# A change to a kernel

A Trainium2 kernel in Tile for eight cores. Each change is traced through the code before it is run; then its result is given, and at the end why.

## The inputs

From the reference program:

~~~python
kernel_name = 'mk_hybrid_d1_jaxref_r8_6378d1'
~~~

The reference program's inputs, by name, type and shape, before any split over the cores:

~~~text
L0_attn_a_x: bfloat16 [2, 1024, 512]
L0_attn_a_bv_q: bfloat16 [4, 128]
L0_attn_a_bv_k: bfloat16 [4, 128]
L0_attn_a_bv_v: bfloat16 [4, 128]
L0_attn_b_Wqkv: bfloat16 [512, 544]
L0_attn_b_Wo: bfloat16 [512, 512]
L0_ffn_weight: bfloat16 [512, 512]
L0_ffn_bias: bfloat16 [512]
L0_ffn_gate_w: bfloat16 [8, 512]
L0_ffn_in_channel_scale: bfloat16 [8, 512]
L0_ffn_out_channel_scale: bfloat16 [8, 512]
~~~

## The kernel

This version passes the check below. Parts that the changes do not touch are left out, as marked.

~~~python
import numpy as np
import ml_dtypes
import concourse.bass as bass
from concourse import mybir
BF = mybir.dt.bfloat16
F32 = mybir.dt.float32
I32 = mybir.dt.int32
AF = mybir.ActivationFunctionType
OP = mybir.AluOpType
AX = mybir.AxisListType
EPS = 1e-5
NEG = -1e30
QLIM2 = 225.0
KLIM2 = 16.0
GROUPS = [list(range(8))]
def input_shard_spec():
    return {"L0_attn_a_x": ("core_a", None, None)}
def _tables():
# ... lines 19 to 22 left out
        for ii in range(32):
            own[pid, 4 * ii + j, ii] = 1.0
        for r in range(32):
            for p in range(128):
                jj, ii = p // 32, p % 32
                if 4 * ii + jj > 4 * r + j:
                    for g in range(4):
                        own[pid, 32 * g + r, 32 + p] = NEG
                if p > 4 * r + j:
                    own[pid, r, 160 + p] = NEG
        kk = np.arange(512)
        kpos = 128 * (kk // 128) + 4 * (kk % 32) + (kk % 128) // 32
        qpos = 4 * np.arange(128) + j
        own[pid, :, 288:800] = np.where(kpos[None, :] > qpos[:, None], NEG, 0.0)
    com = np.zeros((128, 260 + 1024 + 2048 + 1024), np.float32)
    com[:, 0:128] = np.eye(128)
    rr = np.zeros((128, 4, 32))
    for p in range(128):
        rr[p, :, p % 32] = 1.0
    com[:, 128:256] = rr.reshape(128, 128)
    for p in range(128):
        if p % 32 < 16:
            com[p, 256 + p // 32] = 1.0
    kc = np.zeros((128, 8, 128))
    qc = np.zeros((128, 2, 8, 128))
    sm = np.zeros((128, 8, 128))
    slopes = np.array([2.0 ** (-0.25 * (h + 1)) for h in range(32)], np.float64).astype(np.float32)
    hi = slopes.astype(bf).astype(np.float32)
    lo = (slopes - hi).astype(bf).astype(np.float32)
    p = np.arange(128)
    klo = 4 * (p % 32) + p // 32
    for g in range(4):
        b = 32 * g + 16
        for kb in range(8):
            kc[b + 0, kb] = 128 * kb
            kc[b + 1, kb] = 128 * kb
            kc[b + 2, kb] = klo
            kc[b + 3, kb] = klo
            kc[b + 4, kb] = 1.0
            kc[b + 5, kb] = 1.0
        for m in range(8):
            h = 4 * m + g
            qc[b + 0, :, m] = hi[h]
            qc[b + 1, :, m] = lo[h]
            qc[b + 2, :, m] = hi[h]
            qc[b + 3, :, m] = lo[h]
            for hf in range(2):
                qc[b + 4, hf, m] = -slopes[h] * 4 * (128 * hf + np.arange(128))
            sm[h, m, b + 5] = 1.0
    com[:, 260:1284] = kc.reshape(128, 1024)
    com[:, 1284:3332] = qc.reshape(128, 2048)
    com[:, 3332:4356] = sm.reshape(128, 1024)
    return own.astype(bf), com.astype(bf)
def kernel(tc, ins, outs):
    nc = tc.nc
    own_np, com_np = _tables()
    own_d = nc.inline_tensor(own_np, name="own_tab")
    com_d = nc.inline_tensor(com_np, name="com_tab")
    idf_np = np.zeros((128, 130), np.float32)
    idf_np[:, 0:128] = np.eye(128)
    idf_np[:, 128] = (np.arange(128) % 32) < 16
    idf_np[:, 129] = 0.25 * idf_np[:, 128]
    idf_d = nc.inline_tensor(idf_np, name="idf_tab")
    x_in = ins["L0_attn_a_x"]
    with tc.sbuf_pool(name="sb", bufs=1) as sb, tc.sbuf_pool(name="wk", bufs=2) as wk, tc.sbuf_pool(
        name="pp", bufs=6
    ) as pp, tc.psum_pool(name="psc", bufs=2) as psc, tc.psum_pool(name="pav", bufs=2) as pav, tc.psum_pool(
        name="pgen", bufs=2
    ) as pgen:
        pidg = nc.gpsimd.partition_id()
        own = sb.tile([128, 800], BF, name="own")
        nc.gpsimd.dma_start(out=own[:], in_=own_d[bass.ds(pidg, 1)].squeeze(0))
        b4g = nc.gpsimd.snap((pidg // 4) * 4)
# ... lines 96 to 101 stand in the diff
        nc.sync.dma_start(out=x[:, 0:1], in_=xr[:, 0:1])
        nc.scalar.dma_start(out=x[:, 1:2], in_=xr[:, 1:2])
        nc.sync.dma_start(out=x[:, 2:4], in_=xr[:, 2:4])
        nc.scalar.dma_start(out=com[:, 0:260], in_=com_d[:, 0:260])
        idf = sb.tile([128, 130], F32, name="idf")
        bvr = sb.tile([4, 3, 128], BF, name="bvr")
        for i, k in enumerate("qkv"):
            nc.sync.dma_start(out=bvr[:, i], in_=ins["L0_attn_a_bv_" + k][:, :])
# ... lines 110 to 127 stand in the diff
        bib = sb.tile([128, 512], BF, name="bib")
        nc.sync.dma_start(out=bib[:], in_=ins["L0_ffn_bias"][:].partition_broadcast(128))
        ident = com[:, 0:128]
        RM = com[:, 128:256].rearrange("p (a b) -> p a b", a=4)
        gsel = com[:, 256:260]
        KC = com[:, 260:1284].rearrange("p (k c) -> p k c", k=8)
        QC = com[:, 1284:3332].rearrange("p (f m q) -> p f m q", f=2, m=8)
        SELM = com[0:32, 3332:4356].rearrange("p (m c) -> p m c", m=8)
        SEL = own[:, 0:32]
        LB = own[:, 32:160]
        LA = own[:, 160:288]
        MASKN = own[:, 288:800]
        nhalf = sb.tile([128, 8], F32, name="nhalf")
        nc.gpsimd.memset(nhalf[:], -0.5)
        onesb = sb.tile([128, 128], BF, name="onesb")
        nc.vector.memset(onesb[:], 1.0)
        ones512 = sb.tile([128, 128], BF, name="ones512")
        nc.vector.memset(ones512[:], 1.0 / 512.0)
        onesf = sb.tile([128, 1], F32, name="onesf")
        nc.vector.memset(onesf[:], 1.0)
        wqp = sb.tile([128, 4, 32, 32], BF, name="wqp")
        wkv = sb.tile([128, 4, 4, 32], BF, name="wkv")
        kvc = sb.tile([128, 4, 32], BF, name="kvc")
        rmask = idf[:, 128:129]
# ... lines 152 to 157 stand in the diff
        kT = sb.tile([128, 4, 8, 128], BF, name="kT")
        qT = sb.tile([128, 4, 2, 128], BF, name="qT")
        xqT = sb.tile([128, 4, 2, 128], BF, name="xqT")
        ab = sb.tile([4, 3], F32, name="ab")
        bsg = sb.tile([4, 3, 128], F32, name="bsg")
        cT = sb.tile([128, 3, 4], F32, name="cT")
        def binds():
            for i in range(3):
                nc.vector.tensor_reduce(ab[:, i : i + 1], bvr[:, i], axis=AX.X, op=OP.add, apply_absolute_value=True)
            nc.vector.tensor_scalar(ab[:], ab[:], 1.0 / 128.0, None, op0=OP.mult)
            nc.vector.tensor_scalar(bsg[:], bvr[:], 0.0, 2.0, op0=OP.is_ge, op1=OP.mult)
            nc.vector.tensor_scalar(bsg[:], bsg[:], -1.0, None, op0=OP.add)
            for i in range(3):
                nc.vector.tensor_scalar(bsg[:, i], bsg[:, i], ab[:, i : i + 1], None, op0=OP.mult)
            pt = gen([128, 3, 4])
            for i in range(3):
                nc.tensor.transpose(pt[:, i], bsg[:, i], idf[0:4, 0:4])
# ... lines 175 to 208 stand in the diff
                    qT[:, h, hf].rearrange("p (t i) -> p t i", t=4), own_cols, cT[:, 0, h : h + 1], None, op0=OP.mult
                )
            pr = gen([128, 4, 4, 32])
            for t in range(4):
                kb = 4 * hf + t
# ... lines 214 to 224 stand in the diff
                info = []
                for z in range(2):
                    kb = kb2 + z
                    q0 = max(0, 32 * (kb - 4 * hf))
                    n = 128 - q0
                    diag = kb >= 4 * hf
                    pv = ps[:, z, 0 : 4 * n].rearrange("p (h q) -> p h q", h=4)
                    for h in range(4):
                        nc.tensor.matmul(pv[:, h], lhsT=kT[:, h, kb], rhs=qT[:, h, hf, q0:128], start=(h == 0), stop=False, skip_group_check=True)
                    if diag:
                        nc.tensor.matmul(pv[:, :, 0:32], lhsT=LA[0:32], rhs=RM[0:32], start=False, stop=True, skip_group_check=True)
                    info.append((kb, q0, n))
                if info[0][2] == info[1][2]:
                    nc.scalar.activation(P[:], ps[:], AF.Tanh, scale=SC)
                else:
# ... lines 240 to 277 stand in the diff
            for b in range(4):
# ... lines 279 to 306 stand in the diff
            nc.vector.scalar_tensor_tensor(nv[:, 0:1], ss[:, 0:1], ss[:, 0:1], ss[:, 1:2], op0=OP.mult, op1=OP.subtract)
            nc.vector.tensor_scalar(nv[:, 1:2], nv[:, 0:1], -1.0, EPS, op0=OP.mult, op1=OP.add)
# ... lines 309 to 347 stand in the diff
            hT = wk.tile([128, 4, 128], BF, name="hT")
            nc.vector.tensor_tensor(hT[:], xc[:], pi[:], op=OP.mult)
            po = gen([128, 4, 128], name="po")
            if natural:
                nc.tensor.matmul(po[:].rearrange("p a b -> p (a b)"), lhsT=rT[:, 1], rhs=ocs[:], start=True, stop=True)
            else:
                for b in range(4):
# ... lines 355 to 360 stand in the diff
                    nc.tensor.matmul(pmn[:].rearrange("p a b -> p (a b)"), lhsT=hT[:, b], rhs=wbT[:, b], start=(b == 0), stop=(b == 3))
            else:
                for ob in range(4):
                    for b in range(4):
                        nc.tensor.matmul(pmn[:, ob], lhsT=wbT[:, b, 128 * ob : 128 * ob + 128], rhs=hT[:, b], start=(b == 0), stop=(b == 3))
# ... lines 366 to 376 stand in the diff
        KU = sb.tile([128, 8, 128], BF, name="KU")
# ... lines 378 to 394 stand in the diff
            nc.vector.tensor_tensor(k2[:], kn[:], kn[:], op=OP.mult)
# ... lines 396 to 405 stand in the diff
                    for b in range(4):
                        h = 16 * mh + 4 * m
                        w = wqp[:, b, h : h + 4].rearrange("p g c -> p (g c)")
                        nc.tensor.matmul(pq[:, m], lhsT=w, rhs=xT[:, b], start=(b == 0), stop=(b == 3))
# ... lines 410 to 452 stand in the diff
                mx = wk.tile([128, 32, 2], F32, name="mxn")
                for c in range(hf + 1):
                    for h in range(32):
                        m, g = h // 4, h % 4
                        rows = slice(32 * g, 32 * g + 32)
                        pt = psc.tile([128, 2, 512], F32, name="pt", tag="sc")
                        nc.tensor.matmul(
                            pt[:, 0], lhsT=QT[rows, hf, m], rhs=KU[rows, 4 * c : 4 * c + 4].rearrange("p k q -> p (k q)"), start=True, stop=True
                        )
                        if c == hf:
                            sm = wk.tile([128, 512], F32, name="smn")
                            nc.vector.tensor_tensor(sm[:], pt[:, 0], MASKN, op=OP.add)
                            nc.vector.reduce_max(mx[:, h, c : c + 1], sm[:], axis=AX.X)
                        else:
                            nc.vector.reduce_max(mx[:, h, c : c + 1], pt[:, 0], axis=AX.X)
                if hf == 1:
                    nc.vector.tensor_tensor(mx[:, :, 0], mx[:, :, 0], mx[:, :, 1], op=OP.max)
                nm = wk.tile([128, 32], BF, name="nmn")
                nc.vector.tensor_scalar(nm[:], mx[:, :, 0], -1.0, None, op0=OP.mult)
                ptn = gen([32, 128], BF, name="ptn")
                nc.tensor.transpose(ptn[:], nm[:], ident)
                nmT = wk.tile([32, 128], BF, name="nmT")
                nc.vector.tensor_copy(nmT[:], ptn[:])
                for mh in range(2):
                    pmx = gen([128, 4, 128], name="pmx")
                    for m in range(4):
# ... lines 479 to 485 stand in the diff
            for kb in range(4 * hf + 4):
                q0 = max(0, 32 * (kb - 4 * hf))
                items += [(kb, q0, m0, m1) for m0, m1 in ([(0, 4), (4, 8)] if q0 < 64 else [(0, 8)])]
            def scores(it):
                kb, q0, m0, m1 = it
                n = 128 - q0
                w = (m1 - m0) * n
                diag = kb >= 4 * hf
                Ps = []
                for gp in range(2):
# ... lines 496 to 502 stand in the diff
                        for z in range(2):
# ... lines 504 to 514 stand in the diff
                for ma in range(m0, m1, 4):
                    for g in range(4):
                        nc.tensor.matmul(
                            av[ma // 4][32 * g : 32 * g + 32, :, q0:128],
                            lhsT=VA[:, kb],
                            rhs=Ps[g // 2][:, g % 2, (ma - m0) * n : (ma - m0 + 4) * n].rearrange("p (m q) -> p m q", q=n),
                            start=(kb == 0),
                            stop=(kb == last_kb),
                            skip_group_check=True,
# ... lines 524 to 535 stand in the diff
                if mh == 0:
                    nc.vector.tensor_copy(ar[:], av[mh][:])
                else:
                    nc.scalar.copy(ar[:], av[mh][:])
                for m in range(4):
                    nc.tensor.transpose(pT[:, 4 * mh + m].rearrange("p a b -> p (a b)"), ar[:, m], ident)
            rec = wk.tile([128, 8, 4], F32, name="rec")
            nc.vector.reciprocal(rec[:], pT[:, :, :, 16])
            at = wk.tile([128, 8, 4, 16], BF, name="at")
            nc.vector.tensor_tensor(at[:], pT[:, :, :, 0:16], rec[:].unsqueeze(3).to_broadcast([128, 8, 4, 16]), op=OP.mult)
            pa = gen([128, 4, 128], BF, name="pa")
            for b in range(4):
# ... lines 548 to 560 stand in the diff
                (recv,) = cc.sems
                inc = cc.remote_dma_broadcast_einops(EO[hf][:], xo[:].rearrange("p a b -> p (a b)"), remote_sem=recv, repeat="R p f -> S p R f")
                cc.wait_inc(recv, inc, acquire=[EO[hf][:]])
            o = outs[0][:, :, :].rearrange("b (h i j) d -> h i b (j d)", h=2, j=4)
            for b in range(2):
# ... lines 566 to 591 stand in the diff
~~~

## The check

Each version is built for the chip and then run in the instruction-level simulator with its race detector on. The run must end, and the outputs must be finite and agree with the reference within bounds. A version can fail by a data race, a semaphore race, a deadlock, NaN or inf, wrong values, a read of memory that it has not written, or a refusal by the build. The simulator fills memory that was never written with NaN and refuses most reads of bytes that still belong to an earlier tile. Tile gives a tile its slot at its first write; tiles of one tag take their slots in the order in which the code first writes them, while other ready work may be reordered; a deadlock over slots is found when the kernel is built.

## Change 1, to the kernel above

~~~diff
--- before.py
+++ after.py
@@ -96,6 +96,8 @@
         pidv = nc.vector.partition_id()
         b4v = nc.vector.snap((pidv // 4) * 4)
         jv = nc.vector.snap(pidv % 4)
+        pida = nc.scalar.partition_id()
+        b4a = nc.scalar.snap((pida // 4) * 4)
         x = sb.tile([128, 8, 512], BF, name="x")
         com = sb.tile([128, 4356], BF, name="com")
         xr = x_in[0].rearrange("(n p) d -> p n d", p=128)
@@ -110,18 +112,18 @@
         nc.scalar.dma_start(out=idf[:], in_=idf_d[:, :])
         nc.sync.dma_start(out=x[:, 4:6], in_=xr[:, 4:6])
         nc.sync.dma_start(out=x[:, 6:8], in_=xr[:, 6:8])
+        wqr = sb.tile([128, 4, 544], BF, name="wqr")
+        nc.sync.dma_start(out=wqr[:], in_=ins["L0_attn_b_Wqkv"][:, :].rearrange("(n p) d -> p n d", p=128))
         gwr = sb.tile([8, 512], BF, name="gwr")
         nc.sync.dma_start(out=gwr[:], in_=ins["L0_ffn_gate_w"][:, :])
         wraw = sb.tile([128, 4, 512], BF, name="wraw")
         nc.sync.dma_start(out=wraw[:], in_=ins["L0_ffn_weight"][:, :].rearrange("(n p) d -> p n d", p=128))
+        bir = sb.tile([4, 128], BF, name="bir")
+        nc.sync.dma_start(out=bir[:], in_=ins["L0_ffn_bias"][:].rearrange("(b p) -> b p", b=4))
         ics = sb.tile([8, 512], BF, name="ics")
         nc.sync.dma_start(out=ics[:], in_=ins["L0_ffn_in_channel_scale"][:, :])
         ocs = sb.tile([8, 512], BF, name="ocs")
         nc.sync.dma_start(out=ocs[:], in_=ins["L0_ffn_out_channel_scale"][:, :])
-        bir = sb.tile([4, 128], BF, name="bir")
-        nc.sync.dma_start(out=bir[:], in_=ins["L0_ffn_bias"][:].rearrange("(b p) -> b p", b=4))
-        wqr = sb.tile([128, 4, 544], BF, name="wqr")
-        nc.sync.dma_start(out=wqr[:], in_=ins["L0_attn_b_Wqkv"][:, :].rearrange("(n p) d -> p n d", p=128))
         nc.sync.dma_start(out=com[:, 260:4356], in_=com_d[:, 260:4356])
         wo = sb.tile([128, 4, 512], BF, name="wo")
         nc.sync.dma_start(out=wo[:], in_=ins["L0_attn_b_Wo"][:, :].rearrange("(n p) c -> p n c", p=128))
@@ -152,6 +154,12 @@
         kmask = idf[:, 129:130]
         VA = sb.tile([128, 8, 32], BF, name="VA")
         nc.gpsimd.memset(VA[:], 1.0)
+        wz = sb.tile([128, 512], BF, name="wz")
+        nc.vector.memset(wz[:], 0.0)
+        scratch = pav.tile([128, 512], F32, name="scratch", tag="av")
+        def warm(n, src):
+            for _ in range(n):
+                nc.tensor.matmul(scratch[:], lhsT=wz[:, 0:128], rhs=src, start=True, stop=True)
         def gen(shape, dt=F32, name="g"):
             return pgen.tile(shape, dt, name=name, tag="gen")
         xn = sb.tile([128, 8, 512], BF, name="xn")
@@ -175,34 +183,43 @@
             nc.vector.tensor_copy(cT[:], pt[:])
             nc.vector.tensor_tensor(cT[:, 0], cT[:, 0], cT[:, 1], op=OP.mult)
             nc.vector.tensor_scalar(cT[:, 2], cT[:, 2], 0.5, None, op0=OP.mult)
+        SC = 4.0 * 128 ** (-0.5) / 2.0
         def ln0(hf):
+            st = []
             for t2 in range(0, 4, 2):
                 bs = wk.tile([128, 2, 6], F32, name="bs")
                 mv = wk.tile([128, 2, 2], F32, name="mv")
                 for t in range(2):
                     nc.vector.bn_stats(bs[:, t], x[:, 4 * hf + t2 + t])
+                for t in range(2):
                     nc.vector.bn_aggr(mv[:, t], bs[:, t])
                 ve = wk.tile([128, 2], F32, name="ve0")
                 nc.vector.tensor_scalar(ve[:], mv[:, :, 1], EPS, None, op0=OP.add)
                 r = wk.tile([128, 2], F32, name="r0")
                 nc.gpsimd.tensor_tensor(r[:], ve[:], nhalf[:, 0:2], op=OP.pow)
+                st.append((mv, r))
+                yield
+            for t2 in range(0, 4, 2):
+                mv, r = st[t2 // 2]
+                kb = 4 * hf + t2
                 nm = wk.tile([128, 2], F32, name="nm0")
                 nc.vector.scalar_tensor_tensor(nm[:], mv[:, :, 0], -1.0, r[:], op0=OP.mult, op1=OP.mult)
                 for t in range(2):
-                    kb = 4 * hf + t2 + t
-                    if t == 0:
-                        nc.scalar.activation(xn[:, kb], x[:, kb], AF.Identity, scale=r[:, t : t + 1], bias=nm[:, t : t + 1])
+                    if hf == 0:
+                        nc.vector.tensor_scalar(xn[:, kb + t], x[:, kb + t], r[:, t : t + 1], nm[:, t : t + 1], op0=OP.mult, op1=OP.add)
                     else:
-                        nc.vector.tensor_scalar(xn[:, kb], x[:, kb], r[:, t : t + 1], nm[:, t : t + 1], op0=OP.mult, op1=OP.add)
-        def transA(hf):
-            for t2 in range(0, 4, 2):
-                kb = 4 * hf + t2
+                        nc.scalar.activation(xn[:, kb + t], x[:, kb + t], AF.Identity, scale=r[:, t : t + 1], bias=nm[:, t : t + 1])
                 pk = psc.tile([128, 2, 4, 128], BF, name="pk", tag="sc")
                 for t in range(2):
                     for h in range(4):
                         nc.tensor.transpose(pk[:, t, h], xn[:, kb + t, 128 * h : 128 * h + 128], ident)
+                if hf == 0:
+                    warm(2, xn[:, kb + 1])
+                yield
                 nc.scalar.copy(kT[:, :, kb], pk[:, 0])
                 nc.vector.tensor_copy(kT[:, :, kb + 1], pk[:, 1])
+                yield
+        def attnA(hf, res):
             for h in range(4):
                 own_cols = kT[:, h, 4 * hf : 4 * hf + 4].rearrange("p t (i f) -> p t i f", f=4)[:, :, :, bass.ds(jv, 1)].squeeze(3)
                 nc.vector.tensor_scalar(
@@ -214,11 +231,19 @@
                 for h in range(4):
                     nc.tensor.matmul(pr[:, h, t], lhsT=x[:, kb, 128 * h : 128 * h + 128], rhs=SEL, start=(t == 0 and h == 0), stop=True, skip_group_check=True)
             nc.scalar.copy(xqT[:, :, hf], pr[:].rearrange("p h t i -> p h (t i)"))
-        SC = 4.0 * 128 ** (-0.5) / 2.0
-        def attnA(hf):
             acc = pav.tile([128, 4, 128], F32, name="acc", tag="av")
             nkb = 4 * hf + 4
-            first = True
+            first = [True]
+            prev = None
+            def sums(info, P):
+                for z in range(2):
+                    kb, q0, n = info[z]
+                    for h in range(4):
+                        vh = xn[:, kb, 128 * h : 128 * h + 128]
+                        nc.tensor.matmul(acc[:, h, q0:128], lhsT=vh, rhs=onesb[:, 0:n], start=first[0], stop=False, skip_group_check=True)
+                        first[0] = False
+                        nc.tensor.matmul(acc[:, h, q0:128], lhsT=vh, rhs=P[:, z, h * n : h * n + n], start=False, stop=(kb == nkb - 1), skip_group_check=True)
+            yield
             for kb2 in range(0, nkb, 2):
                 ps = psc.tile([128, 2, 512], F32, name="psA", tag="sc")
                 P = pp.tile([128, 2, 512], BF, name="PA", tag="P")
@@ -240,38 +265,42 @@
                     for z in range(2):
                         w = 4 * info[z][2]
                         nc.scalar.activation(P[:, z, 0:w], ps[:, z, 0:w], AF.Tanh, scale=SC)
-                for z in range(2):
-                    kb, q0, n = info[z]
-                    for h in range(4):
-                        vv = xn[:, kb, 128 * h : 128 * h + 128]
-                        nc.tensor.matmul(acc[:, h, q0:128], lhsT=vv, rhs=onesb[:, 0:n], start=first, stop=False, skip_group_check=True)
-                        first = False
-                        nc.tensor.matmul(acc[:, h, q0:128], lhsT=vv, rhs=P[:, z, h * n : h * n + n], start=False, stop=(kb == nkb - 1), skip_group_check=True)
+                if prev is not None:
+                    sums(*prev)
+                prev = (info, P)
+                yield
+            sums(*prev)
             x1 = wk.tile([128, 4, 128], BF, name="x1")
             for h in range(4):
                 nc.vector.scalar_tensor_tensor(x1[:, h], acc[:, h], cT[:, 2, h : h + 1], xqT[:, h, hf], op0=OP.mult, op1=OP.add)
-            return x1
+            res.append(x1)
+            yield
         wbT = sb.tile([128, 4, 512], BF, name="wbT")
-        gw1 = sb.tile([128, 4, 10], BF, name="gw1")
+        gw1 = sb.tile([128, 4, 8], BF, name="gw1")
         biT = sb.tile([128, 4], F32, name="biT")
-        def prep_ffn():
+        wm = sb.tile([128, 544], BF, name="wm")
+        def prep_gate():
             gs = sb.tile([8, 1], F32, name="gs")
-            nc.vector.reduce_sum(gs[:], gwr[:], axis=AX.X)
-            nc.vector.tensor_scalar(gs[:], gs[:], -1.0 / 512.0, None, op0=OP.mult)
             gwc = sb.tile([8, 512], BF, name="gwc")
-            nc.gpsimd.tensor_scalar(gwc[:], gwr[:], gs[:], 0.0, op0=OP.add, op1=OP.add)
-            pg = gen([128, 4, 8], BF)
+            nc.scalar.activation(gwc[:], gwr[:], AF.Copy, scale=-1.0 / 512.0, accum_out=gs[:])
+            nc.scalar.activation(gwc[:], gwr[:], AF.Identity, bias=gs[:])
+            pg = gen([128, 5, 8], BF)
             for b in range(4):
                 nc.tensor.transpose(pg[:, b], gwc[:, 128 * b : 128 * b + 128], ident[0:8, 0:8])
-            nc.vector.tensor_copy(gw1[:, :, 0:8], pg[:])
-            pb = gen([128, 4], BF)
-            nc.tensor.transpose(pb[:], bir[:], ident[0:4, 0:4])
-            nc.vector.tensor_copy(biT[:], pb[:])
+            nc.tensor.transpose(pg[:, 4, 0:4], bir[:], ident[0:4, 0:4])
+            nc.vector.tensor_copy(gw1[:], pg[:, 0:4])
+            nc.vector.tensor_copy(biT[:], pg[:, 4, 0:4])
+            yield
+        def prep_w():
             for hb in range(4):
                 pw = gen([128, 4, 128], BF)
                 for ob in range(4):
                     nc.tensor.transpose(pw[:, ob], wraw[:, ob, 128 * hb : 128 * hb + 128], ident)
                 nc.scalar.activation(wbT[:, hb], pw[:].rearrange("p a b -> p (a b)"), AF.Sign)
+                if hb % 2 == 1:
+                    yield
+        def win(t, c0):
+            return bass.AP(t.tensor, t.offset + c0, [list(t.ap[0]), [16, 16], [1, 32]])
         def prep_qkv():
             pm = gen([128, 512])
             pm2 = gen([128, 32])
@@ -279,28 +308,25 @@
                 nc.tensor.matmul(pm2[:], lhsT=ones512[:], rhs=wqr[:, b, 512:544], start=(b == 0), stop=(b == 3))
             for b in range(4):
                 nc.tensor.matmul(pm[:], lhsT=ones512[:], rhs=wqr[:, b, 0:512], start=(b == 0), stop=(b == 3))
-            wm = sb.tile([128, 544], F32, name="wm")
             nc.scalar.copy(wm[:, 512:544], pm2[:])
             nc.scalar.copy(wm[:, 0:512], pm[:])
+            yield
             nc.gpsimd.tensor_tensor(kvc[:], wqr[:, :, 512:544], wm[:, 512:544].unsqueeze(1).to_broadcast([128, 4, 32]), op=OP.subtract)
             nc.gpsimd.tensor_copy(wkv[:], kvc[:].unsqueeze(2).to_broadcast([128, 4, 4, 32]))
-            def win(t, c0):
-                return bass.AP(t.tensor, t.offset + c0, [list(t.ap[0]), [16, 16], [1, 32]])
-            for mh in range(2):
-                for b in range(4):
-                    nc.gpsimd.tensor_tensor(
-                        wqp[:, b, 16 * mh : 16 * mh + 16], win(wqr[:, b], 256 * mh), win(wm[:], 256 * mh), op=OP.subtract
-                    )
-        def stats(xT, cols, n):
+            yield
+        def prep_win(eng, mh, b):
+            eng.tensor_tensor(wqp[:, b, 16 * mh : 16 * mh + 16], win(wqr[:, b], 256 * mh), win(wm[:], 256 * mh), op=OP.subtract)
+        def stats(xT, cols, n, wn):
+            st = gen([128, 18], name="st")
+            for b in range(4):
+                nc.tensor.matmul(st[:, 0:1], lhsT=xT[:, b], rhs=ones512[:, 0:1], start=(b == 0), stop=(b == 3))
+            for b in range(4):
+                nc.tensor.matmul(st[:, 2 : 2 + n], lhsT=xT[:, b], rhs=cols(b), start=(b == 0), stop=(b == 3))
             sq = wk.tile([128, 4, 128], BF, name="sq")
             nc.vector.tensor_tensor(sq[:], xT[:], xT[:], op=OP.mult)
-            st = gen([128, 18], name="st")
-            for b in range(4):
-                nc.tensor.matmul(st[:, 2 : 2 + n], lhsT=xT[:, b], rhs=cols(b), start=(b == 0), stop=(b == 3))
-            for b in range(4):
-                nc.tensor.matmul(st[:, 0:1], lhsT=xT[:, b], rhs=ones512[:, 0:1], start=(b == 0), stop=(b == 3))
             for b in range(4):
                 nc.tensor.matmul(st[:, 1:2], lhsT=sq[:, b], rhs=ones512[:, 0:1], start=(b == 0), stop=(b == 3))
+            warm(wn, sq[:].rearrange("p a b -> p (a b)"))
             ss = wk.tile([128, 18], F32, name="ss")
             nc.vector.tensor_copy(ss[:, 0 : 2 + n], st[:, 0 : 2 + n])
             nv = wk.tile([128, 2], F32, name="nv")
@@ -309,39 +335,44 @@
             r = wk.tile([128, 1], F32, name="r")
             nc.gpsimd.tensor_tensor(r[:], nv[:, 1:2], nhalf[:, 0:1], op=OP.pow)
             return ss, r
-        def ffn(xT, natural):
-            ss, r = stats(xT, lambda b: gw1[:, b, 0:8], 8)
-            mx = wk.tile([128, 2], F32, name="mx")
-            nc.vector.reduce_max(mx[:, 0:1], ss[:, 2:10], axis=AX.X)
+        def ffn(xT, natural, res, wn=0):
+            pm = gen([128, 128], name="pm")
+            for b in range(4):
+                nc.tensor.matmul(pm[:], lhsT=ones512[:], rhs=xT[:, b], start=(b == 0), stop=(b == 3))
+            pms = wk.tile([128, 128], F32, name="pms")
+            nc.scalar.copy(pms[:], pm[:])
+            ss, r = stats(xT, lambda b: gw1[:, b], 8, wn)
+            yield
+            mx = wk.tile([128, 1], F32, name="mx")
+            nc.vector.reduce_max(mx[:], ss[:, 2:10], axis=AX.X)
             sd = wk.tile([128, 8], F32, name="sd")
-            nc.vector.tensor_scalar(sd[:], ss[:, 2:10], mx[:, 0:1], None, op0=OP.subtract)
+            nc.vector.tensor_scalar(sd[:], ss[:, 2:10], mx[:], None, op0=OP.subtract)
             e = wk.tile([128, 8], F32, name="e")
             sm = wk.tile([128, 2], F32, name="sm")
             nc.scalar.activation(e[:], sd[:], AF.Exp, scale=r[:], accum_out=sm[:, 0:1])
-            nc.vector.reciprocal(sm[:, 1:2], sm[:, 0:1])
-            rt = wk.tile([128, 2, 8], BF, name="rt")
-            nc.vector.tensor_scalar(rt[:, 0], e[:], sm[:, 1:2], None, op0=OP.mult)
-            nc.vector.tensor_scalar(rt[:, 1], e[:], sm[:, 1:2], r[:], op0=OP.mult, op1=OP.mult)
-            pm = gen([128, 128], name="pm")
-            for b in range(4):
-                nc.tensor.matmul(pm[:], lhsT=ones512[:], rhs=xT[:, b], start=(b == 0), stop=(b == 3))
             xc = wk.tile([128, 4, 128], BF, name="xc")
-            nc.vector.tensor_tensor(xc[:], xT[:], pm[:].unsqueeze(1).to_broadcast([128, 4, 128]), op=OP.subtract)
+            nc.vector.tensor_tensor(xc[:], xT[:], pms[:].unsqueeze(1).to_broadcast([128, 4, 128]), op=OP.subtract)
             if natural:
                 px = gen([128, 4, 128], BF, name="px")
                 for b in range(4):
                     nc.tensor.transpose(px[:, b], xT[:, b], ident)
                 xpb = wk.tile([128, 512], BF, name="xpb")
                 nc.vector.tensor_tensor(xpb[:], px[:].rearrange("p a b -> p (a b)"), bib[:], op=OP.add)
-            else:
-                xpb = wk.tile([128, 4, 128], BF, name="xpbT")
-                for b in range(4):
-                    nc.gpsimd.tensor_scalar(xpb[:, b], xT[:, b], 1.0, biT[:, b : b + 1], op0=OP.mult, op1=OP.add)
+            yield
+            nc.vector.reciprocal(sm[:, 1:2], sm[:, 0:1])
+            rt = wk.tile([128, 2, 8], BF, name="rt")
+            nc.vector.tensor_scalar(rt[:, 0], e[:], sm[:, 1:2], None, op0=OP.mult)
+            nc.vector.tensor_scalar(rt[:, 1], e[:], sm[:, 1:2], r[:], op0=OP.mult, op1=OP.mult)
             prt = gen([8, 2, 128], BF, name="prt")
             for z in range(2):
                 nc.tensor.transpose(prt[:, z], rt[:, z], ident)
             rT = wk.tile([8, 2, 128], BF, name="rT")
             nc.vector.tensor_copy(rT[:], prt[:])
+            yield
+            if not natural:
+                xpb = wk.tile([128, 4, 128], BF, name="xpbT")
+                for b in range(4):
+                    nc.gpsimd.tensor_scalar(xpb[:, b], xT[:, b], 1.0, biT[:, b : b + 1], op0=OP.mult, op1=OP.add)
             pi = gen([128, 4, 128], name="pi")
             for b in range(4):
                 nc.tensor.matmul(pi[:, b], lhsT=ics[:, 128 * b : 128 * b + 128], rhs=rT[:, 0], start=True, stop=True)
@@ -355,6 +386,7 @@
                     nc.tensor.matmul(po[:, b], lhsT=ocs[:, 128 * b : 128 * b + 128], rhs=rT[:, 1], start=True, stop=True)
             osc = wk.tile([128, 4, 128], F32, name="osc")
             nc.scalar.copy(osc[:], po[:])
+            yield
             pmn = gen([128, 4, 128], name="pmn")
             if natural:
                 for b in range(4):
@@ -366,11 +398,14 @@
             t = wk.tile([128, 4, 128], BF, name="t")
             nc.vector.tensor_tensor(t[:], pmn[:], osc[:], op=OP.mult)
             x2 = wk.tile([128, 4, 128], BF, name="x2n" if natural else "x2")
-            if natural:
-                nc.vector.tensor_tensor(x2[:].rearrange("p a b -> p (a b)"), t[:].rearrange("p a b -> p (a b)"), xpb[:], op=OP.add)
-            else:
-                nc.vector.tensor_tensor(x2[:], t[:], xpb[:], op=OP.add)
-            return x2
+            nc.vector.tensor_tensor(
+                x2[:].rearrange("p a b -> p (a b)"),
+                t[:].rearrange("p a b -> p (a b)"),
+                xpb[:] if natural else xpb[:].rearrange("p a b -> p (a b)"),
+                op=OP.add,
+            )
+            res.append(x2)
+            yield
         QT = sb.tile([128, 2, 8, 128], BF, name="QT")
         KV = [sb.tile([128, 130], BF, name=f"KV{i}") for i in range(2)]
         EV = [sb.tile([128, 8, 130], BF, name=f"EV{i}") for i in range(2)]
@@ -378,17 +413,15 @@
         VT = sb.tile([32, 8, 128], BF, name="VT")
         vv = sb.tile([128, 2, 2], F32, name="vv")
         flag = [sb.tile([1, 1], I32, name=f"flag{i}") for i in range(2)]
-        def qkv(hf, xT):
+        kmax = [None, None]
+        def qkv(hf, xT, wn=0):
             pkv = gen([128, 128], name="pkv")
             for b in range(4):
                 nc.tensor.matmul(pkv[:], lhsT=wkv[:, b].rearrange("p g c -> p (g c)"), rhs=xT[:, b], start=(b == 0), stop=(b == 3))
-            ss, r = stats(xT, lambda b: kvc[:, b, 0:16], 16)
-            prb = gen([128, 128], name="prb")
-            nc.tensor.matmul(prb[:], lhsT=r[:].to_broadcast([128, 128]), rhs=idf[:, 0:128], start=True, stop=True)
-            rb = wk.tile([128, 2, 128], F32, name="rb")
-            nc.scalar.copy(rb[:, 0], prb[:])
-            nc.vector.tensor_tensor(KV[hf][:, 0:128], pkv[:], rb[:, 0], op=OP.mult)
-            nc.scalar.activation(rb[:, 1], prb[:], AF.Copy, scale=rmask)
+            pks = wk.tile([128, 128], F32, name="pks")
+            nc.scalar.copy(pks[:], pkv[:])
+            ss, r = stats(xT, lambda b: kvc[:, b, 0:16], 16, wn)
+            yield
             kn = wk.tile([128, 16], F32, name="kn")
             nc.vector.tensor_scalar(kn[:], ss[:, 2:18], r[:], 0.25, op0=OP.mult, op1=OP.mult)
             k2 = wk.tile([128, 16], F32, name="k2")
@@ -396,10 +429,17 @@
             ks = wk.tile([128, 1], F32, name="ks")
             nc.vector.reduce_sum(ks[:], k2[:], axis=AX.X)
             nc.vector.tensor_copy(KV[hf][:, 128:130], ks[:].to_broadcast([128, 2]))
+            prb = gen([128, 128], name="prb")
+            nc.tensor.matmul(prb[:], lhsT=r[:].to_broadcast([128, 128]), rhs=idf[:, 0:128], start=True, stop=True)
+            rb = wk.tile([128, 2, 128], F32, name="rb")
+            nc.scalar.copy(rb[:, 0], prb[:])
+            nc.scalar.activation(rb[:, 1], prb[:], AF.Copy, scale=rmask)
+            nc.vector.tensor_tensor(KV[hf][:, 0:128], pks[:], rb[:, 0], op=OP.mult)
             with tc.collective(replica_groups=GROUPS, shared_outs=[EV[hf][:]], sems=1) as cc:
                 (recv,) = cc.sems
                 inc = cc.remote_dma_broadcast_einops(EV[hf][:], KV[hf][:], remote_sem=recv, repeat="R p f -> S p R f")
                 cc.wait_inc(recv, inc, acquire=[EV[hf][:]])
+            yield
             for mh in range(2):
                 pq = gen([128, 4, 128], name="pq")
                 for m in range(4):
@@ -410,43 +450,45 @@
                 ms = slice(4 * mh, 4 * mh + 4)
                 nc.vector.tensor_tensor(QT[:, hf, ms], pq[:], rb[:, 1].unsqueeze(1).to_broadcast([128, 4, 128]), op=OP.mult)
                 nc.vector.tensor_tensor(QT[:, hf, ms], QT[:, hf, ms], QC[:, hf, ms], op=OP.add)
+                yield
             q2 = wk.tile([128, 8, 128], BF, name="q2")
             if hf == 0:
                 nc.scalar.activation(q2[:], QT[:, hf], AF.Square)
             else:
                 nc.gpsimd.tensor_tensor(q2[:], QT[:, hf], QT[:, hf], op=OP.mult)
+            yield
+            src = EV[hf][:, bass.ds(b4v, 4), 0:128].rearrange("p j (k i) -> p k j i", k=4)
+            ks4 = slice(4 * hf, 4 * hf + 4)
+            for k in range(4):
+                nc.vector.scalar_tensor_tensor(
+                    KU[:, 4 * hf + k].rearrange("p (j i) -> p j i", j=4), src[:, k], kmask, KC[:, 4 * hf + k].rearrange("p (j i) -> p j i", j=4),
+                    op0=OP.mult, op1=OP.add,
+                )
+            km = wk.tile([128, 1], F32, name="km")
+            nc.vector.reduce_max(km[:], EV[hf][:, :, 128:129], axis=AX.XY)
+            if hf == 1:
+                nc.vector.tensor_tensor(km[:], km[:], kmax[0][:], op=OP.max)
+            kmax[hf] = km
+            nc.vector.tensor_scalar(vv[:, hf, 1:2], km[:], KLIM2, None, op0=OP.is_gt)
+            srcv = EV[hf][0:32, bass.ds(b4a, 4), 0:128].rearrange("p j (k i) -> p k j i", k=4)
+            nc.scalar.copy(VT[:, ks4].rearrange("p k (j i) -> p k j i", j=4), srcv)
+            yield
             pn = gen([128, 8, 4], name="pn")
             for m in range(8):
                 nc.tensor.matmul(pn[:, m], lhsT=q2[:, m], rhs=gsel, start=(m == 0), stop=True, skip_group_check=True)
             qm = wk.tile([128, 1], F32, name="qm")
             nc.vector.reduce_max(qm[:], pn[:].rearrange("p a b -> p (a b)"), axis=AX.X)
             nc.vector.tensor_scalar(vv[:, hf, 0:1], qm[:], QLIM2, None, op0=OP.is_gt)
-        def unpack(hf):
-            src = EV[hf][:, bass.ds(b4v, 4), 0:128].rearrange("p j (k i) -> p k j i", k=4)
-            ks = slice(4 * hf, 4 * hf + 4)
-            for k in range(4):
-                nc.vector.scalar_tensor_tensor(
-                    KU[:, 4 * hf + k].rearrange("p (j i) -> p j i", j=4), src[:, k], kmask, KC[:, 4 * hf + k].rearrange("p (j i) -> p j i", j=4),
-                    op0=OP.mult, op1=OP.add,
-                )
-            srcv = EV[hf][0:32, bass.ds(b4g, 4), 0:128].rearrange("p j (k i) -> p k j i", k=4)
-            nc.gpsimd.tensor_copy(VT[:, ks].rearrange("p k (j i) -> p k j i", j=4), srcv)
-            pv = gen([128, 4, 32], BF, name="pv")
-            for k in range(4):
-                nc.tensor.transpose(pv[:, k], VT[:, 4 * hf + k], ident[0:32, 0:32])
-            nc.vector.tensor_copy(VA[:, ks, 0:16], pv[:, :, 16:32])
-            km = wk.tile([128, 1], F32, name="km")
-            nc.vector.reduce_max(km[:], EV[hf][:, :, 128:129], axis=AX.XY)
-            if hf == 1:
-                nc.vector.tensor_tensor(km[:], km[:], kmax[0][:], op=OP.max)
-            kmax[hf] = km
-            nc.vector.tensor_scalar(vv[:, hf, 1:2], km[:], KLIM2, None, op0=OP.is_gt)
             pf = gen([1, 2], name="pf")
             nc.tensor.matmul(pf[:], lhsT=onesf[:], rhs=vv[:, hf], start=True, stop=True)
             fs = wk.tile([1, 1], F32, name="fs")
             nc.vector.reduce_sum(fs[:], pf[:], axis=AX.X)
             nc.vector.tensor_copy(flag[hf][:], fs[:])
-        kmax = [None, None]
+            pv = gen([128, 4, 32], BF, name="pv")
+            for k in range(4):
+                nc.tensor.transpose(pv[:, k], VT[:, 4 * hf + k], ident[0:32, 0:32])
+            nc.vector.tensor_copy(VA[:, ks4, 0:16], pv[:, :, 16:32])
+            yield
         def guard(hf):
             fv = nc.values_load(flag[hf][0:1, 0:1], engines=[mybir.EngineType.PE, mybir.EngineType.DVE], min_val=0, max_val=256)
             with tc.If(fv > 0):
@@ -479,7 +521,7 @@
                         nc.tensor.matmul(pmx[:, m], lhsT=SELM[:, 4 * mh + m], rhs=nmT[:], start=True, stop=True)
                     ms = slice(4 * mh, 4 * mh + 4)
                     nc.vector.tensor_tensor(QT[:, hf, ms], QT[:, hf, ms], pmx[:], op=OP.add)
-        def attnB(hf, x2):
+        def attnB(hf, res):
             av = [pav.tile([128, 4, 128], F32, name=f"av{u}", tag="av") for u in range(2)]
             last_kb = 4 * hf + 3
             items = []
@@ -496,7 +538,7 @@
                     ps = psc.tile([128, 2, 512], F32, name="psB", tag="sc")
                     for z in range(2):
                         rows = slice(64 * gp + 32 * z, 64 * gp + 32 * z + 32)
-                        mm = nc.tensor.matmul(
+                        nc.tensor.matmul(
                             ps[:, z, 0:w].rearrange("p (m q) -> p m q", q=n), lhsT=KU[rows, kb], rhs=QT[rows, hf, m0:m1, q0:128], start=True, stop=not diag, skip_group_check=True
                         )
                     if diag:
@@ -504,11 +546,11 @@
                             rows = slice(64 * gp + 32 * z, 64 * gp + 32 * z + 32)
                             for ma in range(m0, m1, 4):
                                 pv = ps[:, z, 0:w].rearrange("p (m q) -> p m q", q=n)[:, ma - m0 : ma - m0 + 4, 0:32]
-                                mm = nc.tensor.matmul(pv, lhsT=LB[rows], rhs=RM[rows], start=False, stop=True, skip_group_check=True)
+                                nc.tensor.matmul(pv, lhsT=LB[rows], rhs=RM[rows], start=False, stop=True, skip_group_check=True)
                     P = pp.tile([128, 2, 512], BF, name="PB", tag="P")
                     nc.scalar.activation(P[:, :, 0:w], ps[:, :, 0:w], AF.Exp)
                     Ps.append(P)
-                return Ps, mm
+                return Ps
             def values(it, Ps):
                 kb, q0, m0, m1 = it
                 n = 128 - q0
@@ -524,12 +566,15 @@
                         )
             prev = None
             for it in items:
-                Ps, mm = scores(it)
+                Ps = scores(it)
                 if prev is not None:
-                    with tc.issue_after(mm.ins):
-                        values(*prev)
+                    values(*prev)
                 prev = (it, Ps)
+                yield
             values(*prev)
+            res.append(av)
+            yield
+        def post(av, x2, res):
             pT = gen([128, 8, 4, 32], BF, name="pT")
             for mh in range(2):
                 ar = wk.tile([128, 4, 128], BF, name=f"ar{mh}")
@@ -548,13 +593,15 @@
                 nc.tensor.transpose(pa[:, b], at[:, 2 * b : 2 * b + 2].rearrange("p a b c -> p (a b c)"), ident)
             aT = wk.tile([128, 4, 128], BF, name="aT")
             nc.vector.tensor_copy(aT[:], pa[:])
+            yield
             px = gen([128, 4, 128], name="pxo")
             for ob in range(4):
                 for b in range(4):
                     nc.tensor.matmul(px[:, ob], lhsT=wo[:, b, 128 * ob : 128 * ob + 128], rhs=aT[:, b], start=(b == 0), stop=(b == 3))
             x3 = wk.tile([128, 4, 128], BF, name="x3")
             nc.vector.tensor_tensor(x3[:], x2[:], px[:], op=OP.add)
-            return x3
+            res.append(x3)
+            yield
         EO = [sb.tile([128, 8, 512], BF, name=f"EO{i}") for i in range(2)]
         def ship(hf, xo):
             with tc.collective(replica_groups=GROUPS, shared_outs=[EO[hf][:]], sems=1) as cc:
@@ -566,26 +613,83 @@
                 (nc.sync if b == 0 else nc.scalar).dma_start(
                     out=o[hf, :, b], in_=EO[hf][:, 4 * b : 4 * b + 4].rearrange("p j d -> p (j d)")
                 )
-        ln0(0)
-        binds()
-        transA(0)
-        x1a = attnA(0)
-        prep_ffn()
-        prep_qkv()
-        ln0(1)
-        x2a = ffn(x1a, False)
-        transA(1)
-        qkv(0, x2a)
-        unpack(0)
-        x1b = attnA(1)
-        guard(0)
-        x2b = ffn(x1b, False)
-        qkv(1, x2b)
-        unpack(1)
-        x3a = attnB(0, x2a)
-        guard(1)
-        x3b = attnB(1, x2b)
-        x4a = ffn(x3a, True)
-        ship(0, x4a)
-        x4b = ffn(x3b, True)
-        ship(1, x4b)
+        def main():
+            def go(g, n=1000):
+                for _ in range(n):
+                    if next(g, 0) == 0:
+                        return
+            R = {k: [] for k in ("x1a", "x1b", "x2a", "x2b", "ava", "avb", "x3a", "x3b", "x4a", "x4b")}
+            warm(16, wz[:])
+            l0, l1 = ln0(0), ln0(1)
+            go(l0, 2)
+            binds()
+            go(l0)
+            a0 = attnA(0, R["x1a"])
+            go(a0, 2)
+            go(prep_gate())
+            go(a0, 1)
+            go(l1, 2)
+            go(a0)
+            pw, pq = prep_w(), prep_qkv()
+            go(pw, 1)
+            f0 = ffn(R["x1a"][0], False, R["x2a"], 6)
+            go(f0, 1)
+            go(pw)
+            go(l1, 1)
+            go(f0, 1)
+            go(pq, 1)
+            go(f0, 1)
+            go(l1, 1)
+            go(f0, 1)
+            go(pq)
+            for b in range(4):
+                prep_win(nc.gpsimd, 0, b)
+            go(l1)
+            go(f0)
+            for b in range(4):
+                prep_win(nc.vector, 1, b)
+            q0 = qkv(0, R["x2a"][0], 6)
+            a1 = attnA(1, R["x1b"])
+            go(q0, 1)
+            go(a1, 1)
+            go(q0, 1)
+            go(a1, 2)
+            go(q0, 1)
+            go(a1, 1)
+            go(q0, 1)
+            go(a1, 1)
+            go(q0)
+            go(a1)
+            guard(0)
+            b0 = attnB(0, R["ava"])
+            f1 = ffn(R["x1b"][0], False, R["x2b"])
+            for _ in range(5):
+                go(f1, 1)
+                go(b0, 1)
+            q1 = qkv(1, R["x2b"][0])
+            for _ in range(8):
+                go(q1, 1)
+                go(b0, 1)
+            go(b0)
+            go(q1)
+            p0 = post(R["ava"][0], R["x2a"][0], R["x3a"])
+            go(p0, 1)
+            guard(1)
+            b1 = attnB(1, R["avb"])
+            go(b1, 1)
+            go(p0, 1)
+            go(b1, 1)
+            go(p0)
+            go(b1, 1)
+            f2 = ffn(R["x3a"][0], True, R["x4a"])
+            for _ in range(5):
+                go(f2, 1)
+                go(b1, 1)
+            ship(0, R["x4a"][0])
+            go(b1)
+            go(post(R["avb"][0], R["x2b"][0], R["x3b"]))
+            go(ffn(R["x3b"][0], True, R["x4b"]))
+            ship(1, R["x4b"][0])
+        E = mybir.EngineType
+        with tc.manual_schedule(engines={E.PE, E.DVE, E.Activation, E.Pool}):
+            main()
~~~

### Trace

1. Hunks, in order:
 - b4a: ACT registers.
 - DMA order: wqr and bir are loaded earlier.
 - wz (1 KiB) and scratch (pav tag "av", one bank), plus `warm`.
 - ln0/transA merged into a generator: tags bs, mv, r0, nm0, and pk in "sc".
 - attnA: `sums` runs one step late; acc in "av".
 - prep_gate/prep_w/prep_qkv: gw1 becomes [128,4,8], wm becomes BF, pg becomes [128,5,8], wqp fill is split between Pool and DVE.
 - stats: group order in st, warm at the end.
 - ffn, qkv (which absorbs unpack), attnB, post: generators; new tiles pms and pks.
 - main: hand order under `tc.manual_schedule` for PE, DVE, ACT and Pool.

2. PSUM space. "sc" is [128,2,512] F32, 4 KiB, two banks × 2 bufs = 4. "av" is one bank × 2 = 2. "gen" is one × 2 = 2. The total is 8 of 8. scratch adds no slot because it shares "av". SBUF gains wz and the 512 B pms/pks pairs and loses half of wm, so no sum is needed.

3. Can scratch starve "av" when order is fixed? First writes run scratch (`warm(16, wz[:])`), acc of a0, acc of a1, av0/av1 of b0, av0/av1 of b1. scratch holds one slot until its last access. Warm counts: ln0 with hf 0, f0 with 6, q0 with 6; f1, q1, f2 and the last ffn use 0. q0's warm is in its first step, `go(q0, 1)`. While it is live only acc0 takes the second slot, and x1a frees that in `go(a0)`. acc1 is first written in `sums`, reached in the second trip of kb2, inside `go(a1, 2)`, after q0's warm. b0's pair is first written in b0's second step (av0) and third step (av1); `go(a1)` has by then issued x1b's reads of acc1. b1's first step is scores only, and `go(p0, 1)`, which copies both av of b0 into ar, precedes it. Every slot's release comes from instructions earlier in program order, so no cycle arises here.

4. "gen", two slots, across yields. ffn stage 1: pm is copied to pms and st to ss before the yield. Stage 2 natural: px is read into xpb. Stage 3: prt goes to rT. Stage 4: pi is read by hT, po by `nc.scalar.copy(osc[:], po[:])`. Stage 5: pmn into t. qkv: pkv to pks, st to ss, prb to rb, pq into QT, pn, pf, pv, each read inside its own step. prep_qkv holds pm and pm2 together and copies both before its yield; when `go(pq, 1)` runs, f0 stands after stage 2 with nothing in "gen". post: pT and pa are both evacuated in its first step. No gen tile is live across a yield.

5. "sc": pk crosses a yield in ln0. For l1 the third step writes pk, then f0/pq steps run, then `go(l1, 1)` copies it. a0 is already finished and a1 not begun, so pk is alone in "sc". For l0, `go(l0)` runs straight through. psA and psB are read by ACT in the step that writes them.

6. wk with two buffers. ln0 keeps (mv, r) for t2 = 0 and 2: two live tiles, two slots. l1's stats come after `go(l0)` has issued all reads of the first pair. x1a/x1b, x2a/x2b and x3a/x3b are two each; natural x2 has its own name "x2n". kmax[0] lives until q1, and km has only two tiles. rb, r, ss: f0 finishes before q0, q0 before f1, f1 before q1. pp has 6: attnB holds at most two items × 2 = 4.

7. Generator counts: does every `R[...][0]` exist when read? `next(g, 0) == 0` stops only on exhaustion, since a yield gives None. a0: step 1 pr/qT, two kb2 trips, then x1; calls 2, 1, rest. f0: 1+1+1+1+rest over five yields; x2a is appended before the fifth. f1 and f2 get five calls, so x2b and x4a exist. q0 has seven yields and ends at `go(q0)`. b0 has 6 items plus a final yield; 5 + 8 calls cover 7, and `go(b0)` follows. b1 has 8 + 4 + 2 = 14 items, finished by `go(b1)`. p0's second call appends x3a before f2 is built. All lists are filled.

8. Writers before readers. gw1 and biT: `go(prep_gate())` before f0. wbT: `go(pw)` before f0's stage 5. kvc/wkv: `go(pq)` before q0. wqp: Pool fills mh 0 and DVE mh 1, both before q0; `win` reaches column 256+240+31 = 527 of 544. cT: `binds()` before a0. kT of half 1: `go(l1)` before a1. VT by ACT for partitions 0:32, then pv transposes it, then VA. All present.

9. New operands. pg[:, 4, 0:4] is written by bir's transpose, and only 0:4 is read; pg[:, 0:4] is full. Bank data is not lost: the Trainium skill's PSUM page says a 1- or 2-byte transpose clears bits and overwrites its own words, and runs of 8 and 4 elements on 4-byte boundaries land in place. gs is the accumulator sum of -gwr/512 in F32, then the bias of the second activation; this equals the old negative mean, and Tile tracks the dependency through gs. KV's product now takes two SBUF inputs, both starting at partition 0. kvc and wqp on Pool read only SBUF.

10. stats order: column 0, then 2:2+n, then column 1, each a closed group of four in one bank. Each `start` clears bits of the bank but, by the same page, not data; finished groups keep their sums. All columns copied into ss, 0 to 1+n, are written. sq is written by DVE before warm reads it.

11. acc: only the first matmul has start; the first trip, kb = 0 with q0 = 0, covers all four h regions, overwriting cleared bits, and later ones add. Delaying `sums` changes neither the order nor that flag (`first[0]`). The final `sums(*prev)` covers the last pair with kb == nkb-1.

12. Bank sharing: pk[:, 0] is read by ACT and pk[:, 1] by DVE in one bank. Tile's bank-level dependencies serialise the two engines, and fixing the issue order does not remove data dependencies.

13. Does q1 beside b0 clash? q1 writes QT[:, 1], KU[:, 4:8], VA[:, 4:8]; b0 reads half 0 only, last_kb = 3. guard(0) runs after `go(q0)` and before b0; guard(1) after `go(q1)` and before b1. Its work is on PE and DVE alone. How the builder treats an If inside the manual order is not visible.

14. Collectives: each core's send precedes its wait in the same qkv step or ship, and all eight cores run the same order, so a blocking wait on any queue is met by sends already issued. VT's dynamic slice uses b4a, an ACT register, on an ACT copy; KU uses b4v on DVE.

15. Values: wm in BF rounds a small column mean by about 2^-9 of itself; subtracted from BF weights, the effect is below their own rounding. The remaining arithmetic is the same with operands moved.

16. No fault was found. The riskiest new access is scratch in the two-slot "av" tag under a fixed order; it closes because the last warm sits in `go(q0, 1)`, before the `go(a1, 2)` that first writes acc1. Remaining risk lies in the unseen behaviour of the manual order around guard and the collectives. The forecast is a pass.

Verdict before the run: it passes the check (chance of passing: 80 in 100).

### Result

The version passed the check.

## Why change 1 passed

A near version deadlocked:

~~~text
concourse.bass_interp.DeadlockException: Deadlock detected!
Tile prb_627 (needed by I-628, InstMatmult from kernel.py::431) is waiting for a slot of tag 'gen' of pool 'pgen' (bufs=2); all of that tag's slots are held by g_602, pkv_565.
If the tiles on a line above must be live at the same time, raise bufs= for their tag or give some of them another tag.
Core 0, ins I-630, InstTensorCopy from kernel.py::433 deadlocked waiting for instruction I-628, InstMatmult from kernel.py::431 to complete in instruction I-630
Core 0, ins I-631, InstActivation from kernel.py::434 deadlocked waiting for instruction I-630, InstTensorCopy from kernel.py::433 to start in instruction I-631
[cut]
~~~

From that version to this one (the hunks that bear on the fault; 4 others are left out):

~~~diff
--- before.py
+++ after.py
@@ -231,4 +231,5 @@
                 for h in range(4):
                     nc.tensor.matmul(pr[:, h, t], lhsT=x[:, kb, 128 * h : 128 * h + 128], rhs=SEL, start=(t == 0 and h == 0), stop=True, skip_group_check=True)
+            nc.scalar.copy(xqT[:, :, hf], pr[:].rearrange("p h t i -> p h (t i)"))
             acc = pav.tile([128, 4, 128], F32, name="acc", tag="av")
             nkb = 4 * hf + 4
@@ -268,6 +269,4 @@
                     sums(*prev)
                 prev = (info, P)
-                if kb2 == 0:
-                    nc.scalar.copy(xqT[:, :, hf], pr[:].rearrange("p h t i -> p h (t i)"))
                 yield
             sums(*prev)
@@ -419,4 +419,6 @@
             for b in range(4):
                 nc.tensor.matmul(pkv[:], lhsT=wkv[:, b].rearrange("p g c -> p (g c)"), rhs=xT[:, b], start=(b == 0), stop=(b == 3))
+            pks = wk.tile([128, 128], F32, name="pks")
+            nc.scalar.copy(pks[:], pkv[:])
             ss, r = stats(xT, lambda b: kvc[:, b, 0:16], 16, wn)
             yield
@@ -433,5 +435,5 @@
             nc.scalar.copy(rb[:, 0], prb[:])
             nc.scalar.activation(rb[:, 1], prb[:], AF.Copy, scale=rmask)
-            nc.vector.tensor_tensor(KV[hf][:, 0:128], pkv[:], rb[:, 0], op=OP.mult)
+            nc.vector.tensor_tensor(KV[hf][:, 0:128], pks[:], rb[:, 0], op=OP.mult)
             with tc.collective(replica_groups=GROUPS, shared_outs=[EV[hf][:]], sems=1) as cc:
                 (recv,) = cc.sems
~~~

The place most likely to break is `go(q0, 1)`, `go(a1, 1)`, `go(q0, 1)` on tag "gen", which has two slots. The rule comes from the message: a tile waits for a slot of its tag until a holder is released. With the order set by hand, that release must not stand behind the waiter.

In this version q0's first step ends with no "gen" tile live: `nc.scalar.copy(pks[:], pkv[:])` is the last read of pkv, and st is copied to ss. a1's first step writes pr and empties it with `nc.scalar.copy(xqT[:, :, hf], ...)` before its yield. prb then finds a slot.

The near version made neither release in those steps. pkv was last read by the KV product, which needs rb and therefore prb. pr's copy stood under `if kb2 == 0:`, in a1's next step, which `main` issues after q0's second step. The message fits: prb_627 waits while g_602 and pkv_565 hold both slots. pr takes the default name "g", so g_602 is likely pr. The blocked `InstTensorCopy` and `InstActivation` are likely the two rb copies.

Either release alone would leave prb a slot by this count; neither was tried separately (not run).

On a chip. No chip run of this version is shown, and a pass in the simulator leaves that open.

The trace in hindsight. The forecast was right. Step 4 decided it: "pkv to pks", "each read inside its own step" and "No gen tile is live across a yield". That is the property the near version lacked. Step 4 does not list attnA's pr or quote its xqT copy, though its closing sentence covers it, and step 16 ranks scratch in "av" as the riskiest access instead of this pair.

Step 14 argues about a blocking wait, which `cc.wait_inc` as called here is not: it holds no engine, and the core's later accesses of EV or EO wait for the count. Its conclusion stands.

Step 13 left the builder's handling of an If inside the manual order open, and step 16 carried that doubt over. The pass settles it for this build and simulation only.

To carry over. When generators are interleaved by hand under a fixed schedule, list for each PSUM tag the tiles still unread at every yield, and check that a waiting tile's slot is freed by something issued before it.
